# A change to a kernel

A Trainium2 kernel in raw Bass. Each change is traced through the code before it is run; then its result is given, and at the end why.

## The inputs

From the reference program:

~~~python
kernel_name = 'mk_flamingo_gated_d2_seqx_r4_5016f5'
~~~

The reference program's inputs, by name, type and shape:

~~~text
x: float32 [8, 256, 512]
ctx_2048: float32 [8, 256, 512]
g_xattn: float32 [2]
g_ffn: float32 [2]
L0_xattn_Wh: float32 [4, 128, 128]
L0_xattn_wg_w: float32 [512, 512]
L0_xattn_wo_w: float32 [512, 512]
L0_xattn_gn_gamma: float32 [512]
L0_xattn_gn_beta: float32 [512]
L0_ffn_W_up: float32 [512, 512]
L0_ffn_W_down: float32 [512, 512]
L0_ffn_W_gate: float32 [8, 512]
L0_ffn_W_expert: float32 [512, 512]
L1_ffn_w_gate: float32 [512, 64]
L1_ffn_w_shared_up: float32 [512, 256]
L1_ffn_w_shared_down: float32 [128, 512]
L1_ffn_w_up: float32 [64, 512, 128]
L1_ffn_w_down: float32 [64, 64, 512]
~~~

## The kernel

This version passes the check below. Parts that the changes do not touch are left out, as marked.

~~~python
from contextlib import ExitStack
import numpy as np
import concourse.bass as bass
from concourse import mybir
F32 = mybir.dt.float32
BF16 = mybir.dt.bfloat16
U32 = mybir.dt.uint32
ALU = mybir.AluOpType
ACT = mybir.ActivationFunctionType
AX = mybir.AxisListType
P = 128
NB, S, D = 8, 256, 512
T = S // P
NT = NB * T
KC = D // P
# ... lines 16 to 24 left out
SH = 128
# ... lines 26 to 42 left out
def build(nc, io, out):
# ... lines 44 to 50 left out
    with ExitStack() as outer:
        def sem(name):
            return outer.enter_context(nc.semaphore(name))
        def sb(name, shape, dt=F32, ctx=outer):
            return ctx.enter_context(nc.sbuf_tensor(name, shape, dt))
# ... lines 56 to 66 left out
        with ExitStack() as mid:
# ... lines 68 to 73 left out
            wsu = sb("wsu", [P, KC, 2 * SH], ctx=mid)
# ... lines 75 to 90 left out
            banks = mid.enter_context(nc.psum_tensor("banks", [P, 2 * KC, D], F32))
# ... lines 92 to 134 left out
def setup_and_scores(nc, io, outer, mid, v):
# ... lines 136 to 139 left out
    sb = lambda n, s, d=F32: mid.enter_context(nc.sbuf_tensor(n, s, d))
    put, banks = v["put"], v["banks"]
    mask = put("mask", [P, T, H0, S], 0)
    cT = [put(f"a_cT{u}", [P, KC, S], 8 + 4 * u) for u in range(2)]
# ... lines 144 to 152 left out
    gates = sb("gates", [P, 4])
# ... lines 154 to 171 left out
    v.update(a_done=at_done, a_stored=stored, a_q_mm=q_mm, a_tanh=tg_done, a_consts=consts_ok, a_const=pool_c, a_v_ok=v_ok)
    def sync(sp):
# ... lines 174 to 180 left out
        def load_ctx(b, u):
            sp.dma_start(cT[u][:, :, :], io["ctxT"][bass.ds(b, 1), :, :].rearrange("o p (k s) -> (o p) k s", k=KC)).then_inc(cT_in[u], 16)
# ... lines 183 to 192 left out
        sp.dma_start(gates[:, :], io["gates"]).then_inc(gates_in, 16)
# ... lines 194 to 233 left out
    def scalar(act):
        act.preload_act_table(ACT.Exp)
        act.wait_ge(gram_mm, 1)
        nc.scalar.activation(gram[:, :, :], pX[:, 0:H0 * P].rearrange("p (h e) -> p h e", h=H0), ACT.Copy).then_inc(gram_ok, 1)
        A = nc.scalar.activation
        def turned(i, u, c):
# ... lines 240 to 242 left out
            A(xnT[u][:, :, :], pX[:, :].rearrange("p (k s) -> p k s", k=KC), ACT.Copy).then_inc(xT_ok, 1)
        def valued(i, u):
            act.wait_ge(v_mm, at(i, u))
            A(val[u][:, :, :], pY[:, :].rearrange("p (t d) -> p t d", t=T), ACT.Copy).then_inc(v_ok, 1)
        def queried(i, u):
            act.wait_ge(q_mm, at(i, u))
            A(qT[:, :, :], pX[:, :].rearrange("p (k s) -> p k s", k=KC), ACT.Copy).then_inc(q_ok, 1)
        turned(0, 0, 0)
        act.wait_ge(gates_in, 16)
        A(tg_x[:, :], gates[:, 0:2], ACT.Tanh).then_inc(tg_done, 1)
        A(tg_f[:, :], gates[:, 2:4], ACT.Tanh).then_inc(tg_done, 1)
# ... lines 254 to 263 left out
    def vector(dve):
# ... lines 265 to 300 left out
        for j, part in enumerate(computed):
            dve.wait_ge(sc_chain, 2 + j)
            nc.vector.scalar_tensor_tensor(out=part(mask), in0=part(AT), scalar=-1.0, in1=part(AT), op0=ALU.mult, op1=ALU.max).then_inc(at_done, 1)
        for j, part in enumerate(computed):
            dve.wait_ge(at_done, 1 + j)
            nc.vector.tensor_scalar(part(AT), part(mask), 1.0, None, ALU.max).then_inc(at_done, 1)
        dve.wait_ge(at_done, 4)
    def tensor(pe):
        mm = nc.tensor.matmul
# ... lines 310 to 312 left out
        for h in range(H0):
            last = mm(pX[:, h * P:(h + 1) * P], whT[:, h, :], whT[:, h, :], start=True, stop=True)
        last.then_inc(gram_mm, 1)
        pe.wait_ge(zero_set, 1)
        for k in range(3):
            mm(pS[k][:, :], zeros[:, 0:P], zeros[:, :], start=True, stop=False, skip_group_check=True)
# ... lines 319 to 326 left out
        def values(i, u):
# ... lines 328 to 331 left out
            for t in range(T):
                for h in range(H0):
                    last = mm(pY[:, t * D + h * P:t * D + (h + 1) * P], cT[u][:, h, t * P:(t + 1) * P], wh[:, h, :], start=True, stop=True)
            last.then_inc(v_mm, 1)
        def queries(i, u):
            pe.wait_ge(xT_ok, at(i, u))
            for h in range(H0):
                last = mm(pX[:, h * S:(h + 1) * S], gram[:, h, :], xnT[u][:, h, :], start=True, stop=True)
            last.then_inc(q_mm, 1)
        def scores(i, u):
            for h in range(H0):
                mm(pS[h // 2][:, (h % 2) * S:(h % 2 + 1) * S], cT[u][:, h, 0:P], qT[:, h, :], start=False, stop=False, skip_group_check=True)
                last = mm(pS[2][:, h * P:(h + 1) * P], cT[u][:, h, P:S], qT[:, h, P:S], start=False, stop=False, skip_group_check=True)
# ... lines 345 to 363 left out
        for k in range(3):
            last = mm(pS[k][:, :], zeros[:, 0:P], zeros[:, :], start=False, stop=True, skip_group_check=True)
# ... lines 366 to 368 left out
F.out0+0 T.S0+1 T.sum1a+2 T.sum1b+2 F.stats+0 T.V4+2 F.norm+0 T.V5+2 T.V6+2 T.Q7+2 F.out1+0 T.S1+1 T.sum1c+2 F.gateA+0 T.add0+2 F.turnA+0 F.turnB+0
R.x0+3 T.S2+1 T.V7+2 T.Z1+2 T.A1+2 R.acc+2 T.add1+2 T.cT+1 F.next+0 F.gateB+0 T.S3+1 T.P0+1 R.stats+2 F.x1a+0 R.keep+2 T.S4+1 T.M0+1 F.x1b+0 T.Q0+1
R.turnA+2 R.norm+2 F.stats2+0 R.turnB+2 F.norm2+0 T.Q1+1 T.V0+1 F.turn2A+0 F.turn2B+0 R.gates+2 T.S5+1 R.top+2 F.best+0 F.mix+0 R.x1+3 T.S6+1 F.upA+0
T.S7+1 F.upB+0 T.Q2+1 F.weight+0 T.P1+1 F.expert0+0 F.expert1+0 R.slots+2 T.sum0a+1 R.x2+3 T.M1+1 R.weigh+2 T.Q3+1 F.down0+0 F.keys+0 R.pos+2 R.x3+3
T.Q4+1 F.down1+0 T.Q5+1 T.sum0b+1 T.sum0c+1 T.V1+1 T.V2+1 F.stats3+0 T.Z0+1 T.V3+1 F.norm3+0 T.A0+1 T.Q6+1
""".split()]
STEPS = 7
ENDING = [(u.split("/")[0], int(u.split("/")[1])) for u in """
F.out0/7 R.x0/4 T.S0/6 F.out1/7 T.sum1a/5 F.stats/7 T.add0/5 T.S1/6 F.norm/7 F.gateA/7 T.Q7/5 T.cT/6 T.sum1b/5 F.turnA/7 T.V4/5 T.sum1c/5 T.V5/5
T.S2/6 F.turnB/7 F.gateB/7 T.S3/6 T.P0/6 T.Z1/5 T.V6/5 R.x1/4 T.V7/5 T.S4/6 T.add1/5 T.A1/5 T.M0/6 R.stats/5 F.x1a/7 T.Q0/6 F.x1b/7 T.Q1/6 R.norm/5
# ... lines 379 to 389 stand in the diff
LB = NB - 1
LATE = (3, 4, 5, 6)
UPS = tuple(c for c in range(NB) if c not in LATE)
RELEASES = {
    "F.out0": ("n_ok", 2, 1), "F.out1": ("n_ok", 2, 2), "F.turnA": ("yT_ok", 2, 1), "F.turnB": ("yT_ok", 2, 2),
    "F.gateA": ("zT_ok", 2, 1), "F.gateB": ("zT_ok", 2, 2), "F.x1a": ("x1_ok", 2, 1), "F.x1b": ("x1_ok", 2, 2),
    "F.turn2A": ("x2T_ok", 2, 1), "F.turn2B": ("x2T_ok", 2, 2), "F.mix": ("mix_ok", 2, 2),
    "F.upA": ("uT_ok", 2, 1), "F.upB": ("uT_ok", 2, 2), "F.expert0": ("e_ok", 2, 1), "F.expert1": ("e_ok", 2, 2),
    "F.down0": ("x2_ok", 2, 1), "F.down1": ("x2_ok", 2, 2),
    "T.M0": ("mrow_ok", 2, 1), "T.M1": ("mrow_ok", 2, 2), "T.Z0": ("sums_ok", 2, 1), "T.Z1": ("sums_ok", 2, 2),
    "R.turnA": ("x4T_ok", 2, 1), "R.turnB": ("x4T_ok", 2, 2), "R.gates": ("mark_ok", 1, 1), "R.pos": ("route_ok", 1, 1),
    "L.M1": ("mrow_ok", 2, 2), "L.Z0": ("sums_ok", 2, 1), "L.V4": ("sums_ok", 2, 2),
# ... lines 402 to 411 stand in the diff
    units[units.index(("F.gateA", 0))] = ("G.gateA", 0)
    units[units.index(("F.gateB", 0))] = ("G.gateB", 0)
    units.insert(units.index(("F.out1", 0)) + 1, ("G.second", 0))
    early = {("F.x1b", 0): (("G.out0", 1), ("G.out1", 1)), ("F.weight", 0): (("F.stats", 1), ("F.norm", 1)),
             ("F.norm3", 0): (("F.turnA", 1), ("F.turnB", 1), ("F.gateA", 1))}
    moved = [(f"F.{n}", 1) for n in ("out0", "out1", "stats", "norm", "turnA", "turnB", "gateA")]
    units = [u for unit in units if unit not in moved for u in (unit, *early.get(unit, ()))]
    return [("G.first", 0)] + units + ENDING
SCHEDULE = schedule()
def occupants():
    placed, holder, last, kept, lent = {}, [None] * (NW + 1), -1, None, False
    free = lambda old, c: (RELEASES[old][0], RELEASES[old][1] * c + RELEASES[old][2])
    for name, b in SCHEDULE:
# ... lines 425 to 427 left out
        elif name == "L.S7b":
            holder[0:2] = [(name, b)] * 2
            last, lent = NW - 1, False
        elif name in RELEASES:
            if (name, b) in CHOSEN:
                slot = CHOSEN[name, b]
# ... lines 434 to 441 left out
            if name == "L.V4":
                kept = (name, b)
        elif name in ("T.A1", "L.A1"):
            kept = None
    return placed
def quad_holders():
    held, lent, waits = ("n_ok", 4), None, {}
    for name, b in SCHEDULE:
        if name in PIECES:
            i, _, _, halved = PIECES[name]
            waits[name, b] = lent if halved else held
            if halved:
                lent = ("mx_ok", 8 * b + i + 1)
            else:
                held = ("mx_ok", 8 * b + i + 1)
# ... lines 457 to 474 left out
def main_loop(nc, io, outer, mid, v):
    sem = lambda n: outer.enter_context(nc.semaphore(n))
    sb = lambda n, s, d=F32: mid.enter_context(nc.sbuf_tensor(n, s, d))
    ident, ident16, ones32, ones16, before16 = (v[n] for n in "ident ident16 ones32 ones16 before16".split())
    mhalf, iota_e, place_e, tg_x, tg_f, AT = (v[n] for n in "mhalf iota_e place_e tg_x tg_f AT".split())
    wg, wo, wupT, wdnT, wmix, wg1, wsu, wsd = (v[n] for n in "wg wo wupT wdnT wmix wg1 wsu wsd".split())
# ... lines 481 to 483 left out
    put, banks, at_done, stored, consts_ok = (v[n] for n in "put banks a_done a_stored a_consts".split())
# ... lines 485 to 489 left out
    acc = [put(f"r_acc{u}", [P, T, D], 64 + 4 * u) for u in range(2)]
# ... lines 491 to 494 left out
    norm = put("f_norm", [P, T, D], 93)
# ... lines 496 to 498 left out
    cT = put("b_cT", [P, KC, S], 109)
    rsum = put("t_rsum", [P, D], 113)[:, :]
    nrT = [put(f"r_nrT{b}", [P, KC, S], 81 + 4 * b) for b in range(len(UPS) - 1)]
# ... lines 502 to 518 left out
    raw = [t[:, 0:2, :].rearrange("p k s -> p (k s)") for t in nrT + [normRT]]
    stR, mvR, vepsR, rstdR = sb("r_st", [P, T, 6]), sb("r_mv", [P, T, 2]), sb("r_veps", [P, T]), sb("r_rstd", [P, T])
    top = sb("r_top", [P, T, 8])
# ... lines 522 to 536 left out
    def bank(name, b):
        return work[WORK[name, b][0]]
# ... lines 539 to 541 left out
    W = {}
# ... lines 543 to 553 left out
        W[name] = sem("b_" + name)
# ... lines 555 to 569 left out
    def sync(sp):
# ... lines 571 to 573 left out
        def t_values(b):
            since(sp, W["pv_mm"], 8 * b)
            sp.dma_start(cT[:, :, :], io["ctxT"][b, :, :].rearrange("p (k s) -> p k s", k=KC)).then_inc(W["cT_in"], 16)
# ... lines 577 to 597 left out
        def r_acc(b):
            sp.wait_ge(W["x3_ok"], 2 * b + 2)
            sp.dma_start(acc_d[b * T:(b + 1) * T, :, :].rearrange("t p d -> p t d"), acc[b % 2][:, :, :]).then_inc(W[f"accst{b % 2}"], 16)
# ... lines 601 to 603 left out
        def shared_rows(b):
            sp.wait_ge(W["x1_ok"], 2 * NB)
            sp.wait_ge(W["nr_kept"], 16 * (UPS[-2] + 1))
            for k, c in enumerate(UPS[:-1]):
                sp.dma_start(nrT[k][:, :, :], nrT_d[c, :, :].rearrange("p (k s) -> p k s", k=KC)).then_inc(W["nr_in"], 16)
# ... lines 609 to 613 left out
    def gpsimd(pool):
# ... lines 615 to 624 left out
            def stage(b):
                pool.wait_ge(W["f_var"], nth_norm(b, k))
                g_.tensor_tensor(rstdF[:, :], vepsF[:, :], mhalf[:, :], ALU.pow).then_inc(W["f_rstd_ok"], 1)
# ... lines 628 to 632 left out
            def stage(b):
                pool.wait_ge(W["r_var"], last(b, t))
                g_.tensor_tensor(rstdR[:, t:t + 1], vepsR[:, t:t + 1], mhalf[:, t:t + 1], ALU.pow).then_inc(W["r_rstd_ok"], 1)
# ... lines 636 to 655 left out
        def add(g):
            def stage(b):
                pool.wait_ge(W["att_ok"], 2 * b + g + 1)
                since(pool, W[f"accst{b % 2}"], 16 * (b // 2))
                g_.tensor_tensor(acc[b % 2][:, g, :], xs[b % 2][:, g, :], att[:, :], ALU.add).then_inc(W["x3_ok"], 1)
# ... lines 661 to 666 left out
            def stage(b):
                if n == 0:
                    pool.wait_ge(W["route_ok"], b + 1)
                    if b == 0:
                        pool.wait_ge(W["xs_zero"], 16 * PAIRS)
                per = T * TOPK // 4
                for j in range(n * per, (n + 1) * per):
                    send_row(b, j // TOPK, j % TOPK)
            return stage
        def last_rows(t, first, end):
            def stage(b):
                pool.wait_ge(W["route_ok"], last(b, t))
                for k in range(first, end):
                    send_row(b, t, k)
            return stage
        steps({"R.stats": r_rsqrt, "F.stats": f_rsqrt(1), "F.stats2": f_rsqrt(2), "F.stats3": f_rsqrt(3),
               "T.add0": add(0), "T.add1": add(1), "T.sum0a": sum_up(0, 1), "T.sum0b": sum_up(0, 2), "T.sum0c": sum_up(0, 3),
               "L.sum0a": sum_up(0, 1), "L.sum0b": sum_up(0, 2), "L.sum0c": sum_up(0, 3),
               "T.sum1a": sum_up(1, 1), "T.sum1b": sum_up(1, 2), "T.sum1c": sum_up(1, 3),
               "R.x0": send_rows(0), "R.x1": send_rows(1), "R.x2": send_rows(2), "R.x3": send_rows(3),
               "L.stats0": last_rsqrt(0), "L.stats1": last_rsqrt(1),
               "L.rows0a": last_rows(0, 0, 4), "L.rows0b": last_rows(0, 4, TOPK), "L.rows1": last_rows(1, 0, TOPK)})
    def scalar(act):
        A = nc.scalar.activation
        act.wait_ge(consts_ok, 5)
        def f_affine(half):
            def stage(b):
                if b == 0:
                    act.wait_ge(v["gate_in"], 16 * 3)
                act.wait_ge(W["nT_mm"], 2 * b + half + 1)
                p = halves(bank(f"F.turn{'AB'[half]}", b))
                for j in range(2):
                    k = 2 * half + j
                    done = A(hT[:, k, :], p[:, j, :], ACT.Identity, bias=beta[:, k:k + 1], scale=gamma[:, k:k + 1])
                done.then_inc(W["yT_ok"], 1)
            return stage
        def f_turn2(half):
            def stage(b):
                act.wait_ge(W["x2T_mm"], 2 * b + half + 1)
                A(normT[:, 2 * half:2 * half + 2, :], halves(bank(f"F.turn2{'AB'[half]}", b)), ACT.Copy).then_inc(W["x2T_ok"], 1)
            return stage
        def f_best(b):
            act.wait_ge(W["gap_ok"], b + 1)
            p = halves(bank("F.mix", b))
            for t in range(T):
                done = A(p[:, t, 0:1], m8[:, t, 0:1], ACT.Exp, bias=m8[:, t, 1:2], scale=-1.0)
            done.then_inc(W["egap_ok"], 1)
        def f_up(half):
            def stage(b):
                act.wait_ge(W["up_mm"], 2 * b + half + 1)
                A(hT[:, 2 * half:2 * half + 2, :], halves(bank(f"F.up{'AB'[half]}", b)), ACT.Relu).then_inc(W["uT_ok"], 1)
            return stage
        def rows_of(g):
            def stage(b):
                act.wait_ge(W["mT_mm"], 2 * b + g + 1)
                A(mrow[g][:, :], bank(f"{'TL'[b == LB]}.M{g}", b)[:, :].bitcast(BF16)[:, 0:D], ACT.Copy).then_inc(W["mrow_ok"], 1)
            return stage
        def exps(s):
            g, n = s // KC, s % KC
            def stage(b):
                e = 8 * b + s
                since(act, W["pv_mm"], e - NP + 1)
                before = 2 * b + g - 1
                since(act, W["sum_ok"], 3 * before + (1, 1, 2, 3)[n])
                act.wait_ge(W["st_mm"], e + 1)
                A(probs[s % NP][:, :, :], quad[:, :, :], ACT.Exp, scale=SCALE1).then_inc(W["exp_ok"], 1)
            return stage
        def last_exps(n):
            def stage(b):
                act.wait_ge(W["pv_mm"], 8 * b - NP + n + 1)
                if n >= KC:
                    act.wait_ge(W["sum_ok"], 3 * nth_sum(b, 0) + (1, 1, 2, 3)[n - KC])
                act.wait_ge(W["st_mm"], 8 * b + n + 1)
                A(probs[n % NP][:, :, :], quad[:, :, :], ACT.Exp, scale=SCALE1).then_inc(W["exp_ok"], 1)
            return stage
        def keep(g):
            def stage(b):
                act.wait_ge(W["pv_mm"], 8 * b + 4 * g + 4)
                since(act, W["x3_ok"], 2 * b + g)
                A(att[:, :], pV[:, :], ACT.Copy).then_inc(W["kept_ok"], 1)
            return stage
        def r_turn(half):
            def stage(b):
                act.wait_ge(W["x4T_mm"], 2 * b + half + 1)
                since(act, W["nr_kept"], 16 * b)
                A(normRT[:, 2 * half:2 * half + 2, :], halves(bank(f"R.turn{'AB'[half]}", b)), ACT.Copy).then_inc(W["x4T_ok"], 1)
            return stage
        def r_exps(part):
            def stage(b):
                each, ts, n = tiles(b, part)
                act.wait_ge(W["top_ok"], n)
                A(etop[:, ts, :], top[:, ts, :], ACT.Exp, scale=-1.0).then_inc(W["etop_ok"], 1)
                act.wait_ge(W["etop_ok"], 2 * n - 1)
                A(etop[:, ts, :], etop[:, ts, :], ACT.Identity, bias=ones32[:, 0:1]).then_inc(W["etop_ok"], 1)
            return stage
        def last_turn(t):
            def stage(b):
                act.wait_ge(W["x4T_mm"], 2 * b + t + 1)
                act.wait_ge(W["nr_kept"], 16 * b)
                A(normRT[:, :, t * P:(t + 1) * P], bank(f"L.turn{t}", b)[:, :].rearrange("p (k s) -> p k s", k=KC), ACT.Copy).then_inc(W["x4T_ok"], 1)
# ... lines 767 to 772 left out
        def clearing(stage, when):
            def both(b):
                stage(b)
                if when(b) and fills:
                    clear(*fills.pop(0))
            return both
        stages = {"F.turnA": f_affine(0), "F.turnB": f_affine(1), "F.turn2A": f_turn2(0), "F.turn2B": f_turn2(1), "F.best": f_best,
                  "F.upA": f_up(0), "F.upB": f_up(1), "T.M0": rows_of(0), "T.M1": rows_of(1), "T.V3": keep(0), "T.V7": keep(1),
                  "R.turnA": r_turn(0), "R.turnB": r_turn(1), "R.pos": r_exps(None),
                  "L.M0": rows_of(0), "L.M1": rows_of(1), "L.V3": keep(0), "L.K1": keep(1),
                  "L.V7": lambda b: keep(1)(b) if b == LB else None}
        for t in range(T):
            stages[f"L.turn{t}"] = last_turn(t)
            stages[f"L.pos{t}"] = r_exps(t)
        for s in range(NG * KC):
            stages[f"T.Q{s}"] = exps(s)
            stages[f"L.Q{s}"] = last_exps(s)
        for name in ("F.turnA", "F.turnB", "F.turn2A", "F.turn2B", "F.best", "F.upA", "F.upB"):
            stages[name] = clearing(stages[name], lambda b: b > 0)
        for name in ["T.M0", "T.M1"] + [f"T.Q{s}" for s in range(NG * KC)]:
            stages[name] = clearing(stages[name], lambda b: b < 2)
# ... lines 794 to 803 stand in the diff
        V = nc.vector
        done = {"f": 0, "t": 0, "r": 0}
        dve.wait_ge(v["a_tanh"], 2)
        dve.wait_ge(consts_ok, 5)
        def link(stream, ins):
            s = W[stream + "_chain"]
            done[stream] += 1
            ins.then_inc(s, 1)
            dve.wait_ge(s, done[stream])
        def moments(stream, st, mv, veps, ok):
# ... lines 814 to 823 left out
        def f_norm(b):
# ... lines 825 to 827 left out
            for t in range(T):
                V.tensor_scalar(norm[:, t, :], out_bank(t, b)[:, :], mvF[:, t, 0:1], rstdF[:, t:t + 1],
                                ALU.subtract, ALU.mult).then_inc(W["n_ok"], 1)
        def f_gate(half):
            def stage(b):
                dve.wait_ge(W["yT_ok"], 2 * b + half + 1)
                dve.wait_ge(W["gate_mm"], 2 * b + half + 1)
                V.scalar_tensor_tensor(out=zT[:, 2 * half:2 * half + 2, :], in0=halves(quad[:, G - 1 - half, :] if b == 0 else bank(f"F.gate{'AB'[half]}", b)), scalar=0.0,
                                       in1=hT[:, 2 * half:2 * half + 2, :], op0=ALU.max, op1=ALU.mult).then_inc(W["zT_ok"], 1)
            return stage
        def f_res1(t):
            def stage(b):
                dve.wait_ge(W["x1_mm"], 2 * b + t + 1)
                if t == 0:
                    dve.wait_ge(W["x_in"], 16 * (b + 1))
                V.scalar_tensor_tensor(out=xs[b % 2][:, t, :], in0=bank(f"F.x1{'ab'[t]}", b)[:, :], scalar=tg_x[:, 0:1],
                                       in1=xin[:, t, :], op0=ALU.mult, op1=ALU.add).then_inc(W["x1_ok"], 1)
# ... lines 845 to 851 left out
        def f_norm2(b):
            dve.wait_ge(W["f_rstd_ok"], nth_norm(b, 2))
            for t in range(T):
                V.tensor_scalar(norm[:, t, :], xs[b % 2][:, t, :], mvF[:, t, 0:1], rstdF[:, t:t + 1],
                                ALU.subtract, ALU.mult).then_inc(W["x2n_ok"], 1)
        def f_best(b):
            dve.wait_ge(W["lg_mm"], b + 1)
            p = halves(bank("F.mix", b))
# ... lines 860 to 862 left out
        def f_weight(b):
            dve.wait_ge(W["egap_ok"], b + 1)
            x, p = xs[b % 2], halves(bank("F.mix", b))
# ... lines 866 to 871 left out
        def f_expert(t):
            def stage(b):
                x = xs[b % 2]
                dve.wait_ge(W["ex_mm"], 2 * b + t + 1)
                V.scalar_tensor_tensor(out=x[:, t, MIX:D], in0=bank(f"F.expert{t}", b)[:, 0:D - MIX], scalar=rw[:, t:t + 1],
                                       in1=x[:, t, MIX:D], op0=ALU.mult, op1=ALU.add).then_inc(W["e_ok"], 1)
            return stage
        def f_down(t):
            def stage(b):
                x = xs[b % 2]
                dve.wait_ge(W["dn_mm"], 2 * b + t + 1)
                dve.wait_ge(W["mix_ok"], 2 * b + t + 1)
                dve.wait_ge(W["e_ok"], 2 * b + t + 1)
                V.scalar_tensor_tensor(out=x[:, t, :], in0=bank(f"F.down{t}", b)[:, :], scalar=tg_f[:, 0:1], in1=x[:, t, :],
                                       op0=ALU.mult, op1=ALU.add).then_inc(W["x2_ok"], 1)
# ... lines 887 to 898 left out
        def maxima(n):
            g, m = n // KC, n % KC
            def stage(b):
                dve.wait_ge(W["s_mm"], 8 * b + n + 1)
                if m == 0:
                    since(dve, W["nmp_ok"], 2 * b + g - 1)
                V.tensor_reduce(nmx[g][:, m, :], quad[:, :, :], axis=AX.X, op=ALU.max, negate=True).then_inc(W["mx_ok"], 1)
            return stage
        def last_maxima(name):
            i, n, qs, halved = PIECES[name]
            g, m = n // KC, n % KC
            def stage(b):
                dve.wait_ge(W["s_mm"], 8 * b + i + 1)
                V.tensor_reduce(nmx[g][:, m, qs], (pair_b if halved else quad)[:, :, :], axis=AX.X, op=ALU.max, negate=True).then_inc(W["mx_ok"], 1)
            return stage
        def parts(g):
            def stage(b):
                dve.wait_ge(W["mx_ok"], 8 * b + (KC * (g + 1) if b < LB else (5, 13)[g]))
                dve.wait_ge(W["zero_ok"], 1)
                since(dve, W["mT_mm"], 2 * b + g)
                link("t", V.tensor_copy(nmp[:, :, :, 0], nmx[g][:, :, :]))
                link("t", V.tensor_tensor(nmr[:, 0, :, :], nmx[g][:, :, :], nmp[:, :, :, 0], ALU.subtract))
                link("t", V.tensor_copy(nmp[:, :, :, 1], nmr[:, 0, :, :]))
                link("t", V.tensor_tensor(nmr[:, 1, :, :], nmr[:, 0, :, :], nmp[:, :, :, 1], ALU.subtract))
                V.tensor_copy(nmp[:, :, :, 2], nmr[:, 1, :, :]).then_inc(W["nmp_ok"], 1)
            return stage
        def attended(g):
            def stage(b):
# ... lines 927 to 930 left out
                z = bank(f"{'TL'[b == LB]}.Z{g}" if by_pool(b, g) else f"L.V{KC * g}", b)
# ... lines 932 to 941 left out
        def last_add(g):
            def stage(b):
                dve.wait_ge(W["att_ok"], 2 * b + g + 1)
                dve.wait_ge(W[f"accst{b % 2}"], 16 * (b // 2))
                V.tensor_tensor(acc[b % 2][:, g, :], xs[b % 2][:, g, :], att[:, :], ALU.add).then_inc(W["x3_ok"], 1)
# ... lines 947 to 954 left out
            def stage(b):
                dve.wait_ge(W["x3_ok"], 2 * b + t + 1)
                link("r", V.bn_stats(stR[:, t, :], acc[b % 2][:, t, :]))
                link("r", V.bn_aggr(mvR[:, t, :], stR[:, t, :]))
                V.tensor_scalar(vepsR[:, t:t + 1], mvR[:, t, 1:2], LN_EPS, None, ALU.add).then_inc(W["r_var"], 1)
# ... lines 960 to 963 left out
            def stage(b):
                dve.wait_ge(W["r_rstd_ok"], last(b, t))
                if t == 0:
                    dve.wait_ge(W[f"xscat{b % 2}"], 16 * T * TOPK * (b // 2))
                    dve.wait_ge(W["x4T_mm"], 2 * b)
                V.tensor_scalar(normR[b % 2][:, t, 0:D], acc[b % 2][:, t, :], mvR[:, t, 0:1], rstdR[:, t:t + 1],
                                ALU.subtract, ALU.mult).then_inc(W["x4n_ok"], 1)
                if t == 0:
                    next_tokens(b)
# ... lines 973 to 982 left out
        def r_top(part):
            def stage(b):
# ... lines 985 to 988 left out
                gates = lambda t: bank("R.gates", b) if part is None else bank(f"L.gates{t}", b)
# ... lines 990 to 1038 left out
            def stage(b):
                each, ts, n = tiles(b, part)
                dve.wait_ge(W["etop_ok"], 2 * n)
                link("r", V.reciprocal(sig[:, ts, :], etop[:, ts, :]))
                link("r", V.tensor_reduce(wsum[:, 0, ts], sig[:, ts, 0:TOPK], axis=AX.X, op=ALU.add))
                link("r", V.reciprocal(wsum[:, 1, ts], wsum[:, 0, ts]))
                for t in each:
                    V.tensor_scalar(comb_all[:, b * T + t, :], sig[:, t, 0:TOPK], wsum[:, 1, t:t + 1], tg_f[:, 1:2], ALU.mult, ALU.mult)
            return stage
        stages = {"G.gateA": f_gate(0), "G.gateB": f_gate(1), "F.stats": f_stats, "F.norm": f_norm, "F.stats2": f_stats2, "F.norm2": f_norm2, "F.best": f_best, "F.weight": f_weight,
                  "F.stats3": f_stats3, "F.norm3": f_norm3, "T.P0": parts(0), "T.P1": parts(1), "T.A0": attended(0), "T.A1": attended(1),
                  "R.stats": r_stats, "R.norm": r_norm, "R.top": r_top(None), "R.slots": r_slots(None), "R.weigh": r_weigh(None),
                  "L.P0": parts(0), "L.P1": parts(1), "L.A0": attended(0), "L.A1": attended(1)}
        for t in range(T):
# ... lines 1053 to 1057 left out
            stages[f"L.stats{t}"] = last_stats(t)
            stages[f"L.norm{t}"] = last_norm(t)
            stages[f"L.top{t}"] = r_top(t)
            stages[f"L.slots{t}"] = r_slots(t)
            stages[f"L.weigh{t}"] = r_weigh(t)
        for n in range(KC * NG):
            stages[f"T.S{n}"] = maxima(n)
        for name in PIECES:
            stages[name] = last_maxima(name)
        steps(stages)
    def tensor(pe):
        mm, tr = nc.tensor.matmul, nc.tensor.transpose
        def open_bank(name, b):
            k, before = WORK[name, b]
            if before:
                pe.wait_ge(W[before[0]], before[1])
            return work[k]
# ... lines 1075 to 1085 left out
        def by_rows(dst, lhs, w, t, ready=None, first=0):
            for k in range(KC):
                if ready and k % 2 == 0:
                    pe.wait_ge(ready, first + k // 2)
                ins = mm(dst, lhs[:, k, t * P:(t + 1) * P], w[:, k, :], start=(k == 0), stop=(k == KC - 1))
            return ins
        def by_features(dst, w, rhs, half, ready=None, first=0):
            for j in range(2):
                o = 2 * half + j
                for k in range(KC):
                    if ready and j == 0 and k % 2 == 0:
                        pe.wait_ge(ready, first + k // 2)
                    ins = mm(dst[:, j * S:(j + 1) * S], w[:, k, o * P:(o + 1) * P], rhs[:, k, :], start=(k == 0), stop=(k == KC - 1))
            return ins
        def f_out(s):
            def stage(b):
# ... lines 1102 to 1107 left out
                dst = quad[:, s, :] if b == 1 else open_bank(f"F.out{s}", b)
                for h in range(H0):
                    for t in range(T):
                        ins = mm(dst[:, h * P:(h + 1) * P], AT[:, t, h, s * P:(s + 1) * P],
# ... lines 1112 to 1114 left out
        def f_turn(half):
            def stage(b):
                transposes(open_bank(f"F.turn{'AB'[half]}", b), norm, half, W["n_ok"], 2 * b + 1).then_inc(W["nT_mm"], 1)
            return stage
        def f_gate(half):
            def stage(b):
                if half == 0:
                    pe.wait_ge(W["xnT_in"], 16 * (b + 1))
                by_features(open_bank(f"F.gate{'AB'[half]}", b), wg, xnT, half).then_inc(W["gate_mm"], 1)
# ... lines 1124 to 1130 left out
        def f_x1(t):
            def stage(b):
                if b == 0:
                    pe.wait_ge(v["wo_in"], 16)
                by_rows(open_bank(f"F.x1{'ab'[t]}", b)[:, :], zT, wo, t, W["zT_ok"], 2 * b + 1).then_inc(W["x1_mm"], 1)
            return stage
        def f_turn2(half):
            def stage(b):
                transposes(open_bank(f"F.turn2{'AB'[half]}", b), norm, half, W["x2n_ok"], 2 * b + 1).then_inc(W["x2T_mm"], 1)
            return stage
        def f_mix(b):
            if b == 0:
                pe.wait_ge(v["ffn_in"], 16 * 3)
            dst = halves(open_bank("F.mix", b))
# ... lines 1145 to 1147 left out
        def f_up(half):
            def stage(b):
                if b == 0:
                    pe.wait_ge(v["ffn_in"], 16 * 3)
                by_features(open_bank(f"F.up{'AB'[half]}", b), wupT, normT, half, W["x2T_ok"], 2 * b + 1).then_inc(W["up_mm"], 1)
            return stage
        def f_expert(t):
            def stage(b):
                pe.wait_ge(W["x2T_ok"], 2 * b + 2)
                by_rows(open_bank(f"F.expert{t}", b)[:, 0:D - MIX], normT, wmix[:, :, D // 2:EX], t).then_inc(W["ex_mm"], 1)
            return stage
        def f_down(t):
            def stage(b):
                by_rows(open_bank(f"F.down{t}", b)[:, :], hT, wdnT, t, W["uT_ok"], 2 * b + 1).then_inc(W["dn_mm"], 1)
            return stage
        def scores(n):
            g, m = n // KC, n % KC
            def stage(b):
                if m == 0:
                    pe.wait_ge(W["q_ok"], 2 * b + g + 1)
                if n == 0:
                    pe.wait_ge(W[f"key_in{b % 2}"], 16 * (b // 2 + 1))
                open_quad(f"T.S{n}", b)
                for q in range(G):
                    r = slice(q * HD, (q + 1) * HD)
                    ins = mm(quad[:, q, :], qry[b % 2][r, g, m * P:(m + 1) * P], key[b % 2][r, g, :], start=True, stop=True)
                ins.then_inc(W["s_mm"], 1)
            return stage
        def last_scores(name):
            i, n, qs, halved = PIECES[name]
            g, m = n // KC, n % KC
            def stage(b):
                if n in (0, KC):
                    pe.wait_ge(W["q_ok"], 2 * b + g + 1)
                if i == 0:
# ... lines 1183 to 1188 stand in the diff
                open_quad(name, b)
                dst = pair_b if halved else quad
                for q in range(qs.start, qs.stop):
                    r = slice(q * HD, (q + 1) * HD)
                    ins = mm(dst[:, q - qs.start, :], qry[b % 2][r, g, m * P:(m + 1) * P], key[b % 2][r, g, :], start=True, stop=True)
                ins.then_inc(W["s_mm"], 1)
            return stage
        def last_weighted(s):
            g, n = s // KC, s % KC
            def stage(b):
# ... lines 1199 to 1201 left out
                z = open_bank(f"L.V{s}", b) if n == 0 else bank(f"L.V{KC * g}", b)
                for q in range(G):
                    r = (g * G + q) * HD
                    mm(pV[q * HD:(q + 1) * HD, :], cT[:, n, r:r + HD], probs[s % NP][:, q, :], start=(n == 0), stop=(n == KC - 1))
                for q in range(G):
                    ins = mm(z[q * HD:(q + 1) * HD, :], ones32[:, :], probs[s % NP][:, q, :], start=(n == 0), stop=(n == KC - 1))
                ins.then_inc(W["pv_mm"], 1)
            return stage
        def rows_of(g):
            def stage(b):
                pe.wait_ge(W["nmp_ok"], 2 * b + g + 1)
                dst = open_bank(f"{'TL'[b == LB]}.M{g}", b)[:, :].bitcast(BF16)
                for m in range(KC):
                    ins = tr(dst[:, m * P:(m + 1) * P], nmp[:, m, :, :].rearrange("p h k -> p (h k)"), ident16[:, :])
                ins.then_inc(W["mT_mm"], 1)
            return stage
        def shifted(s):
            g, n = s // KC, s % KC
            def stage(b):
                if n == 0:
                    pe.wait_ge(W["mrow_ok"], 2 * b + g + 1)
                open_quad(f"{'TL'[b == LB]}.Q{s}", b)
                for q in range(G):
                    r = slice(q * HD, (q + 1) * HD)
                    mm(quad[:, q, :], key[b % 2][r, g, n * P:(n + 1) * P], qry[b % 2][r, g, :], start=True, stop=False)
                for q in range(G):
                    r = slice(q * HD, q * HD + 3)
                    ins = mm(quad[:, q, :], ones16[r, :], mrow[g][r, :], start=False, stop=True)
                ins.then_inc(W["st_mm"], 1)
            return stage
        def weighted(s):
            g, n = s // KC, s % KC
            def stage(b):
                pe.wait_ge(W["exp_ok"], 8 * b + s + 1)
                if s == 0:
                    pe.wait_ge(W["cT_in"], 16 * (b + 1))
                if n == 0:
                    since(pe, W["kept_ok"], 2 * b + g)
                for q in range(G):
                    r = (g * G + q) * HD
                    ins = mm(pV[q * HD:(q + 1) * HD, :], cT[:, n, r:r + HD], probs[s % NP][:, q, :], start=(n == 0), stop=(n == KC - 1))
                ins.then_inc(W["pv_mm"], 1)
            return stage
        def sums(g):
            def stage(b):
                dst = open_bank(f"{'TL'[b == LB]}.Z{g}", b)
                pe.wait_ge(W["sum_ok"], 3 * nth_sum(b, g) + 3)
                for q in range(G):
                    ins = mm(dst[q * HD:(q + 1) * HD, :], ones32[:, :], psum0[:, q, :], start=True, stop=True)
                ins.then_inc(W["z_mm"], 1)
            return stage
        def r_turn(half):
            def stage(b):
                if b == 0:
                    pe.wait_ge(v["route_in"], 16 * 3)
                transposes(open_bank(f"R.turn{'AB'[half]}", b), normR[b % 2], half, W["x4n_ok"], 2 * b + 1).then_inc(W["x4T_mm"], 1)
            return stage
        def r_gates(b):
            pe.wait_ge(W["x4T_ok"], 2 * b + 2)
            dst = open_bank("R.gates", b)
# ... lines 1262 to 1264 left out
        def last_turn(t):
            def stage(b):
                pe.wait_ge(W["x4n_ok"], 2 * b + t + 1)
                dst = open_bank(f"L.turn{t}", b)
                for k in range(KC):
                    ins = tr(dst[:, k * P:(k + 1) * P], normR[b % 2][:, t, k * P:(k + 1) * P], ident[:, :])
                ins.then_inc(W["x4T_mm"], 1)
            return stage
        def last_gates(t):
            def stage(b):
                pe.wait_ge(W["x4T_ok"], 2 * b + t + 1)
                by_rows(open_bank(f"L.gates{t}", b)[:, 0:E1], normRT, wg1, t).then_inc(W["gt_mm"], 1)
            return stage
        def last_pos(t):
            def stage(b):
                pe.wait_ge(W["m_ok"], last(b, t))
                dst = open_bank(f"L.pos{t}", b)
                mm(dst[:, 0:E1], before16[:, :], chosen16[:, t, :], start=True, stop=False)
                if t == 1:
                    mm(dst[:, 0:E1], ones16[:, :], chosen16[:, 0, :], start=False, stop=False)
                mm(dst[:, 0:E1], ones16[:, :], cum16[b % 2][:, :], start=False, stop=True).then_inc(W["pos_mm"], 1)
# ... lines 1286 to 1296 stand in the diff
            dst = open_bank("R.pos", b)
            for t in range(T):
                mm(dst[:, t * E1:(t + 1) * E1], before16[:, :], chosen16[:, t, :], start=True, stop=False)
                if t == 1:
                    mm(dst[:, t * E1:(t + 1) * E1], ones16[:, :], chosen16[:, 0, :], start=False, stop=False)
                ins = mm(dst[:, t * E1:(t + 1) * E1], ones16[:, :], cum16[b % 2][:, :], start=False, stop=True)
            ins.then_inc(W["pos_mm"], 1)
        stages = {"G.first": first_gate, "G.second": second_gate, "F.mix": f_mix, "T.M0": rows_of(0), "T.M1": rows_of(1), "T.Z0": sums(0), "T.Z1": sums(1),
                  "R.gates": r_gates, "R.pos": r_pos, "L.M0": rows_of(0), "L.M1": rows_of(1)}
        for t in range(T):
            c = "AB"[t]
            stages[f"F.out{t}"] = stages[f"G.out{t}"] = f_out(t)
            stages[f"F.turn{c}"] = f_turn(t)
            stages[f"F.gate{c}"] = f_gate(t)
            stages[f"F.x1{'ab'[t]}"] = f_x1(t)
            stages[f"F.turn2{c}"] = f_turn2(t)
            stages[f"F.up{c}"] = f_up(t)
            stages[f"F.expert{t}"] = f_expert(t)
            stages[f"F.down{t}"] = f_down(t)
            stages[f"R.turn{c}"] = r_turn(t)
            stages[f"L.turn{t}"] = last_turn(t)
# ... lines 1318 to 1324 stand in the diff
            stages[f"T.S{n}"] = scores(n)
            stages[f"T.Q{n}"] = stages[f"L.Q{n}"] = shifted(n)
            stages[f"T.V{n}"] = weighted(n)
        for name in PIECES:
            stages[name] = last_scores(name)
        steps(stages)
    v.update(W=W, quad=quad, work=work, pV=pV, xg=xg, eo=eo, xT=xT, e_acc=e_acc, diag=diag, shT=shT, raw=raw)
    return dict(sync=sync, gpsimd=gpsimd, scalar=scalar, vector=vector, tensor=tensor)
def ring_turns(banks, tiles, halves):
    fills = []
# ... lines 1335 to 1343 left out
    before = {f: (copied(*fills[i - banks]), halves * fills[i - banks][1] + fills[i - banks][2] + 1)
              for i, f in enumerate(fills) if i >= banks}
# ... lines 1346 to 1350 left out
def experts(nc, io, out, outer, mid, v):
# ... lines 1352 to 1355 left out
    sb = lambda n, s, d=F32: mid.enter_context(nc.sbuf_tensor(n, s, d))
    ident, comb_all = v["ident"], v["comb_all"]
    xs_d, y_d, acc_d, w_in = v["xs_d"], v["y_d"], v["acc_d"], v["w_in"]
    wu, wd, both = pair_weights(v)
# ... lines 1360 to 1364 left out
    W, xg, eo, xT, acc, diag, shT, wsd, raw, tg_f = (v[n] for n in "W xg eo xT e_acc diag shT wsd raw tg_f".split())
    xT = xT + [v["AT"]]
    lateT = [xT[(PAIRS - 3 + n // 2) % 3][:, n % 2, :, :] for n in range(len(LATE))]
    wsu, nrT_d = v["wsu"], v["nrT_d"]
# ... lines 1369 to 1372 left out
    slot_of, before = ring_turns(len(ring), HC, HT)
# ... lines 1374 to 1385 left out
    def sync(sp):
# ... lines 1387 to 1395 left out
        def load_acc():
            sp.wait_ge(W["shT_ok"], len(UPS))
# ... lines 1398 to 1400 left out
            sp.dma_start(acc[:, acc_slot(first):acc_slot(NT - 1) + 1, :], acc_d[first:NT, :, :].rearrange("i p d -> p i d")).then_inc(W["acc_in"], 16)
# ... lines 1402 to 1442 left out
    def scalar(act):
        A = nc.scalar.activation
        def turned(p, e):
            act.wait_ge(T_mm, HC * p + HT * e + 1)
            since(act, up_mm[e], p - 2)
            A(xT[p % 3][:, e, :, 0:P], ring[slot_of["turn", p, e, 0]][:, :].rearrange("p (k s) -> p k s", k=KC), ACT.Copy).then_inc(xA_ok, 1)
        def gated(p, e):
            act.wait_ge(up_mm[e], p + 1)
            since(act, h_ok, 2 * p - 1 + e)
            A(gate[e * HE:(e + 1) * HE, :], pU[e][(1 - e) * HE:(2 - e) * HE, 0:CAP], ACT.Silu).then_inc(gate_ok[e], 1)
        def evicted(p, t):
# ... lines 1454 to 1456 left out
            A(eo[p % OB][:, t, :], ring[slot_of["down", p, t, 0]][:, :], ACT.Copy).then_inc(oA_ok, 1)
# ... lines 1458 to 1460 left out
        def shared_silu(b):
            act.wait_ge(W["raw_ok"], b + 1)
            A(shT[:, UPS[b], :], raw[b][:, S:2 * S], ACT.Silu).then_inc(W["es_ok"], 1)
# ... lines 1464 to 1484 left out
        def late_silu(n):
            act.wait_ge(late_mm, n + 1)
            A(shT[:, LATE[n], :], pU[n % 2][:, S:2 * S], ACT.Silu).then_inc(late_act, 1)
# ... lines 1488 to 1490 left out
        for i in range(NT):
# ... lines 1492 to 1494 left out
            act.dma_start(out.rearrange("b (t p) d -> (b t) p d", p=P)[i, :, :], acc[:, acc_slot(i), :]).then_inc(out_st, 16)
        act.wait_ge(out_st, 16 * NT)
    def vector(dve):
# ... lines 1498 to 1555 left out
        for i in range(NT):
# ... lines 1557 to 1570 left out
            V.tensor_tensor(acc[:, acc_slot(i), :], acc[:, acc_slot(i), :], pD[i % HC][:, :], ALU.add).then_inc(part_ok, 1)
    def tensor(pe):
        mm, tr = nc.tensor.matmul, nc.tensor.transpose
# ... lines 1574 to 1588 left out
        def up(p, e):
# ... lines 1590 to 1608 left out
        for p in range(2):
            for e in range(2):
                transpose(p, e)
                if p == 0 and e == 1:
# ... lines 1613 to 1616 left out
                    pe.wait_ge(W["raw_ok"], len(UPS))
# ... lines 1618 to 1627 left out
        def halves(i):
            j = 2 * i
            u = j % (XB + OB)
            if i == 0:
                pe.wait_ge(W["shT_ok"], len(UPS))
# ... lines 1633 to 1667 left out
def kernel(x, ctx_2048, g_xattn, g_ffn, L0_xattn_Wh, L0_xattn_wg_w, L0_xattn_wo_w, L0_xattn_gn_gamma,
# ... lines 1669 to 1675 left out
    arrays = {
# ... lines 1677 to 1679 left out
        "gates": c(np.concatenate([np.tile(a(g_xattn)[None, :], (P, 1)), np.tile(a(g_ffn)[None, :], (P, 1))], axis=1)),
# ... lines 1681 to 1702 left out
~~~

## The check

Each version is built for the chip and then run in the instruction-level simulator with its race detector on. The run must end, and the outputs must be finite and agree with the reference within bounds. A version can fail by a data race, a semaphore race, a deadlock, NaN or inf, wrong values, a read of memory that it has not written, or a refusal by the build. The simulator fills memory that was never written with NaN and refuses most reads of bytes that still belong to an earlier tile.

## Change 1, to the kernel above

~~~diff
--- before.py
+++ after.py
@@ -379,11 +379,12 @@
 F.stats2/7 T.V0/6 R.turnA/5 R.turnB/5 T.V1/6 F.norm2/7 T.S5/6 F.turn2A/7 F.turn2B/7 R.gates/5 T.S6/6 F.keys/7 F.mix/7 R.top/5 F.best/7 T.S7/6 T.P1/6
 F.upA/7 T.Q2/6 F.weight/7 F.upB/7 F.expert0/7 T.Q3/6 T.M1/6 R.x2/4 R.weigh/5 F.expert1/7 T.sum0a/6 R.pos/5 T.V2/6 T.sum0b/6 T.Q4/6 R.keep/5 L.load/7 R.slots/5
 F.down0/7 T.sum0c/6 T.Q5/6 F.down1/7 T.Q6/6 T.V3/6 T.Z0/6 T.Q7/6 F.stats3/7 R.x3/4 F.norm3/7 T.A0/6 L.V4/6 L.S0/7 L.S1a/7 T.add0/6 R.x0/5 L.V5/6 L.S2/7 L.S1b/7
-L.V6/6 R.x1/5 L.S3/7 L.V7/6 T.cT/7 L.more/7 L.P0/7 L.M0/7 L.K1/6 L.Q0/7 T.A1/6 L.S4a/7 R.x2/5 T.add1/6 L.S4b/7 L.Q1/7 L.V0/7 R.x3/5 R.stats/6 L.S5a/7
-L.sum0a/7 L.Q2/7 L.S5b/7 L.V1/7 R.norm/6 L.S6a/7 L.sum0b/7 L.Q3/7 R.turnA/6 L.S6b/7 L.V2/7 L.S7a/7 L.sum0c/7 R.turnB/6 L.V3/7 L.S7b/7 R.gates/6
-R.acc/5 R.acc/6 R.keep/6 L.P1/7 L.M1/7 R.top/6 L.Z0/7 L.Q4/7 R.pos/6 R.slots/6 R.x0/6 L.A0/7 R.weigh/6 L.add0/7 L.stats0/7 R.x1/6 L.Q5/7 L.V4/7 L.norm0/7
-R.x2/6 L.Q6/7 L.V5/7 L.turn0/7 L.Q7/7 L.gates0/7 L.top0/7 L.V6/7 R.x3/6 L.pos0/7 L.slots0/7 L.V7/7 L.up0/7 L.A1/7 L.up1/7 L.add1/7 L.stats1/7 L.rows0a/7
-L.rows0b/7 L.norm1/7 L.turn1/7 L.gates1/7 L.top1/7 L.pos1/7 L.slots1/7 L.rows1/7 L.weigh0/7 L.weigh1/7 L.up2/7 L.up3/7 F.next/7
+L.V6/6 R.x1/5 L.S3/7 L.V7/6 T.cT/7 L.more/7 L.up0a/7 L.up0b/7 L.P0/7 L.M0/7 L.K1/6 L.up0c/7 L.up0d/7 L.Q0/7 T.A1/6 L.S4a/7 R.x2/5 T.add1/6 L.up1a/7 L.up1b/7
+L.S4b/7 L.Q1/7 L.V0/7 R.x3/5 R.stats/6 L.S5a/7 L.sum0a/7 L.up1c/7 L.Q2/7 L.S5b/7 L.up1d/7 L.V1/7 L.S6a/7 R.norm/6 L.sum0b/7 L.Q3/7 L.S6b/7 L.V2/7
+R.turnA/6 L.S7a/7 L.sum0c/7 L.V3/7 R.turnB/6 L.S7b/7 R.gates/6 R.acc/5 R.acc/6 R.keep/6 L.P1/7 L.M1/7 R.top/6 L.Z0/7 L.Q4/7 R.pos/6 R.slots/6 R.x0/6
+L.A0/7 R.weigh/6 L.add0/7 L.stats0/7 R.x1/6 L.Q5/7 L.V4/7 L.norm0/7 R.x2/6 L.Q6/7 L.V5/7 L.turn0/7 L.Q7/7 L.gates0/7 L.top0/7 L.V6/7 R.x3/6 L.pos0/7
+L.slots0/7 L.V7/7 L.up2/7 L.A1/7 L.add1/7 L.stats1/7 L.rows0a/7 L.rows0b/7 L.norm1/7 L.turn1/7 L.gates1/7 L.top1/7 L.pos1/7 L.slots1/7 L.rows1/7
+L.weigh0/7 L.weigh1/7 L.up3/7 F.next/7
 """.split()]
 NW = 3
 NP = 4
@@ -402,10 +403,12 @@
     "L.turn0": ("x4T_ok", 2, 1), "L.turn1": ("x4T_ok", 2, 2), "L.gates0": ("mark_ok", 1, 1), "L.gates1": ("mark_ok", 1, 2),
     "L.pos0": ("route_ok", 1, 1), "L.pos1": ("route_ok", 1, 2), "L.M0": ("mrow_ok", 2, 1), "L.S7b": ("mx_ok", 8, 13),
 } | {f"L.up{c}": ("raw_ok", 0, c + 1) for c in range(len(UPS))}
+PARTED = (0, 1)
+RELEASES |= {f"L.up{c}a": RELEASES.pop(f"L.up{c}") for c in PARTED}
 PIECES = {name: (i, n, slice(2 * half, 2 * half + 2) if halved else slice(0, G), halved) for i, (name, n, half, halved) in enumerate((
     ("L.S0", 0, 0, False), ("L.S1a", 1, 0, True), ("L.S2", 2, 0, False), ("L.S1b", 1, 1, True), ("L.S3", 3, 0, False),
     *((f"L.S{n}{'ab'[half]}", n, half, True) for n in range(KC, 2 * KC) for half in range(2))))}
-CHOSEN = {("L.V4", 6): 2, ("L.M0", 7): 0, ("R.turnA", 6): 2, ("R.turnB", 6): 2, ("R.gates", 6): 2}
+CHOSEN = {("L.V4", 6): 2, ("L.up0a", 7): 1, ("L.M0", 7): 0, ("L.up1a", 7): 2, ("R.turnA", 6): 2, ("R.turnB", 6): 2, ("R.gates", 6): 2}
 QUADS = {f"{p}.{u}{n}": (s, n + 1) for u, s in (("S", "mx_ok"), ("Q", "exp_ok")) for n in range(8) for p in "TL" if p + u != "LS"}
 def schedule():
     units = [(name, s - lag) for s in range(STEPS) for name, lag in ORDER if 0 <= s - lag < NB]
@@ -794,10 +797,10 @@
         def shared_raw(c):
             def stage(b):
                 act.wait_ge(W["su_mm"], c + 1)
-                A(raw[c], bank(f"L.up{c}", b)[:, :], ACT.Copy).then_inc(W["raw_ok"], 1)
+                A(raw[c], bank(f"L.up{c}a" if c in PARTED else f"L.up{c}", b)[:, :], ACT.Copy).then_inc(W["raw_ok"], 1)
             return stage
         for c in range(len(UPS)):
-            stages[f"L.up{c}"] = shared_raw(c)
+            stages[f"L.up{c}d" if c in PARTED else f"L.up{c}"] = shared_raw(c)
         steps(stages)
         assert not fills
     def vector(dve):
@@ -1183,6 +1186,7 @@
                     pe.wait_ge(W[f"key_in{b % 2}"], 16 * (b // 2 + 1))
                 if name == "L.S4a":
                     pe.wait_ge(W["mrow_ok"], 2 * b + 1)
+                    pe.wait_ge(W["raw_ok"], 1)
                 if name == "L.S1a":
                     for s, count in WORK[name, b]:
                         pe.wait_ge(W[s], count)
@@ -1286,11 +1290,22 @@
             return stage
         def shared_up(c):
             def stage(b):
-                if c == 0:
-                    pe.wait_ge(W["nr_in"], 16 * (len(UPS) - 1))
                 if UPS[c] == LB:
                     pe.wait_ge(W["x4T_ok"], 2 * b + 2)
                 by_features(open_bank(f"L.up{c}", b), wsu, normRT if UPS[c] == LB else nrT[c], 0).then_inc(W["su_mm"], 1)
+            return stage
+        def shared_up_part(c, part):
+            j = part // 2
+            def stage(b):
+                if part == 0:
+                    if c == 0:
+                        pe.wait_ge(W["nr_in"], 16 * (len(UPS) - 1))
+                        pe.wait_ge(W["mx_ok"], 8 * b + PIECES["L.S1b"][0] + 1)
+                    open_bank(f"L.up{c}a", b)
+                for k in range(2 * (part % 2), 2 * (part % 2) + 2):
+                    ins = mm(bank(f"L.up{c}a", b)[:, j * S:(j + 1) * S], wsu[:, k, j * P:(j + 1) * P], nrT[c][:, k, :], start=(k == 0), stop=(k == KC - 1))
+                if part == 3:
+                    ins.then_inc(W["su_mm"], 1)
             return stage
         def r_pos(b):
             pe.wait_ge(W["m_ok"], b + 1)
@@ -1318,7 +1333,11 @@
             stages[f"L.gates{t}"] = last_gates(t)
             stages[f"L.pos{t}"] = last_pos(t)
         for c in range(len(UPS)):
-            stages[f"L.up{c}"] = shared_up(c)
+            if c in PARTED:
+                for part in range(4):
+                    stages[f"L.up{c}{'abcd'[part]}"] = shared_up_part(c, part)
+            else:
+                stages[f"L.up{c}"] = shared_up(c)
         stages["L.Z0"] = sums(0)
         for n in range(KC * NG):
             stages[f"L.V{n}"] = last_weighted(n) if n >= KC else weighted(n)
~~~

### Trace

1. The hunks in order:
- ENDING: adds `L.up0a..d` and `L.up1a..d` early, moves `L.up2` up to just behind `L.V7`, leaves `L.up3` late, and shifts `R.norm/6`, `R.turnA/6`, `R.turnB/6` and `L.V3/7` slightly.
- `PARTED`, `RELEASES`: `L.up0` and `L.up1` become `L.up0a` and `L.up1a`.
- `CHOSEN`: `L.up0a` gets work bank 1, `L.up1a` bank 2.
- ScalarE `shared_raw`: bank name and stage name.
- TensorE `L.S4a`: an added wait `raw_ok >= 1`.
- TensorE: the `nr_in` wait moves to `shared_up_part`, which also waits on `mx_ok`.
- TensorE stage table: four parts for c = 0 and 1.

2. Names. `UPS` is (0, 1, 2, 7), so `L.up0..3` exist. `RELEASES.pop` runs while the right side is built, then the new keys are merged, giving `L.up0a -> ("raw_ok", 0, 1)` and `L.up1a -> ("raw_ok", 0, 2)`. Parts b, c and d are not in `RELEASES`, so they take no bank. ScalarE has a stage only under `L.up0d` and `L.up1d`, which looks up `bank("L.up0a", b)`, the placed name. Every lookup has a key.

3. Arithmetic of the parts. Part 0 has j = 0, k = 0, 1; part 1 has j = 0, k = 2, 3; part 2 has j = 1, k = 0, 1; part 3 has j = 1, k = 2, 3. Destination columns are `j*S:(j+1)*S`, weights `wsu[:, k, j*P:(j+1)*P]`. `by_features` with half 0 has o = j, so the operands are the same. Each j starts at k = 0 and stops at k = 3.

4. Does the start of j = 1 harm j = 0 in the same bank? By the Trainium skill (PSUM page), a first matmul clears the written bits of the whole bank, not its data. The j = 0 sum has already received k = 3, so nothing adds to it later. For c = 1 the j = 1 group stays open from `L.up1c` over `L.Q2` and `L.S5b` to `L.up1d`. Those write quad and `pair_b`, while `L.up1a` sits in bank 2. The group's bits survive.

5. Bank 1 and the lent pair. `pair_b` is two work banks, and `holder[0:2]` at `L.S7b` shows that they are 0 and 1. Halved pieces from `L.S1a` on use them. `L.up0a` comes after `L.S1b`, whose VectorE maximum must have read the bank. `PIECES["L.S1b"][0]` is 3, so the wait is `mx_ok >= 8*7+3+1 = 60`. VectorE increments once for each of S0, S1a, S2, S1b: 57, 58, 59, 60. S3 makes 61 and is not needed, since it uses quad. The read is closed by that wait.

6. The other side: `L.S4a` writes bank 1 again. It now waits `raw_ok >= 1`, incremented by ScalarE's copy out of bank 1 in `L.up0d`. Bank 0 holds `L.M0`, covered by `mrow_ok >= 15`. Between `L.up0a` and `L.S4a` the only other unit that takes a work bank is `L.M0`, chosen as 0. Both banks are free at S4a.

7. Bank 2. Its previous holder is `L.V4/6`, with release `sums_ok >= 2*6+2 = 14`. `T.A1/6` stands before `L.up1a` in the schedule. The next chosen user is `R.turnA/6`, which should wait `raw_ok >= 2`, from `L.up1d`, listed well earlier. No other unit in `RELEASES` lies between. Part of the placement code is left out; the printed `free` and `CHOSEN` lines give these waits.

8. Counts. ScalarE runs up0d, up1d, up2, up3, raising `raw_ok` to 1, 2, 3, 4. TensorE raises `su_mm` only on part 3 for c = 0, 1, then in `shared_up` for 2, 3. `act.wait_ge(W["su_mm"], c + 1)` matches. Each semaphore has one incrementing engine, so no increment can stand in for another.

9. In-place copy. `raw[0]` is `nrT[0][:, 0:2, :]`, an operand of the matmuls. ScalarE writes it after `su_mm >= 1`, which the last of 8 matmuls raises. The skill's TensorE page says matmuls complete in program order, so all reads of `nrT[0]` are over. The same holds for `raw[1]` with `su_mm >= 2`.

10. Operand readiness. `nr_in >= 48` is awaited in part 0 of c = 0, which precedes up1 and up2 on TensorE; three loads of 16 give 48 in full. `wsu` is now read earlier, but still after batches 0 to 5 of routing; the line that loads it is left out, and the wait visible near it, `route_in` 48 at `R.turn` of b = 0, is long past. The removed `nr_in` wait in `shared_up` thus loses nothing.

11. Can TensorE block for ever on `nr_in`? `shared_rows` waits `x1_ok >= 16` (F.x1b/7, far earlier) and `nr_kept >= 48` (batches 0 to 2). `T.cT/7` on the same queue waits `pv_mm >= 56`, raised by `L.V7/6`, ahead of `L.up0a` on TensorE. The stage name that carries `shared_rows` is left out; `L.more/7`, unmoved and just ahead of `L.up0a`, fits, but this stays unproved.

12. Cross-engine order for up0. TensorE: up0a, up0b, M0, up0c, up0d, Q0, S4a. ScalarE: M0, K1/6, up0d, Q0. `L.K1/6` needs `pv_mm >= 56` and `x3_ok >= 13`, both earlier work. VectorE reaches `L.P0/7` after S3, independently of up0. So `raw_ok` 1 arrives before S4a without a cycle.

13. For up1, TensorE waits `sums_ok >= 14` after S4a. VectorE has `T.A1/6` ahead of its own S4a maximum, so it needs no later TensorE work. ScalarE's up1d comes after Q2, while TensorE issues Q2 before up1d. No cycle.

14. Reordered units. `L.V3/7` now precedes `R.turnB/6`: ScalarE's `keep(0)` waits `pv_mm >= 60` and `x3_ok >= 14`, from V3 and `T.add1/6`, both earlier. `R.norm/6` after `L.S6a` likely waits only on GpSimd's result from `R.stats/6`, which is also earlier. TensorE's turnA needs `x4n_ok >= 13`, from that norm. These remain consistent with one list order.

15. Late rotation. With up0 and up1 gone from the tail, up2 takes the next work bank after `L.pos0`, with the holder's release computed anew; `L.pos1` or another successor waits `raw_ok >= 3`, whose ScalarE stage precedes it. `L.up3` keeps `x4T_ok >= 16` before reading `normRT`. Any rotation gives a backward wait, likely.

16. Weighing: the riskiest new access is the write of up0 into bank 1, lent to the score pair. `mx_ok >= 60` closes it before and `raw_ok >= 1` after. The remaining doubt is the left-out carrier of `shared_rows` and the placement lines. The forecast is that the check is met.

Verdict before the run: it passes the check (chance of passing: 86 in 100).

### Result

The version passed the check. It also gave the right result on a Trainium2 chip.

## Why change 1 passed

A near version failed with a data race:

~~~text
PsumBankConflict: PSUM bank conflict (core 0): PE WRITE(banks) and the earlier DVE READ(banks) both use PSUM bank 5, partitions 0-31, and nothing orders them: the earlier instruction is DVE instruction #725 and engine PE is only synchronized with DVE instructions through #724.
Prior Instruction I-4507 : DVE TensorReduce wait:S[b_s_mm]>=60 out=[dt.float32@t_nmx0_set+6:[[16, 128], [1, 2]]] in=[dt.float32@banks_set+2048:[[4096, 128], [512, 2], [1, 512]]] op=AluOpType.max axis=AxisListType.X negate=True  update:S[b_mx_ok]++1
[cut]
~~~

From that version to this one:

~~~diff
--- before.py
+++ after.py
@@ -1301,4 +1301,5 @@
                     if c == 0:
                         pe.wait_ge(W["nr_in"], 16 * (len(UPS) - 1))
+                        pe.wait_ge(W["mx_ok"], 8 * b + PIECES["L.S1b"][0] + 1)
                     open_bank(f"L.up{c}a", b)
                 for k in range(2 * (part % 2), 2 * (part % 2) + 2):
~~~

The tightest place is `("L.up0a", 7): 1`: it writes work bank 1 just after that bank served as half of the score pair. The release kept by `open_bank` does not by itself cover the pair's reader.

The near version lacked only `pe.wait_ge(W["mx_ok"], 8 * b + PIECES["L.S1b"][0] + 1)`, which is 8·7+3+1 = 60. The prior instruction named is a maximum with `b_s_mm>=60`, reading two banks from element 2048 (banks 4 and 5) and writing `nmx0` at offset 6, so m = 1, q = 2, 3: `L.S1b`. The PE write to bank 5 is likely the first matmul of `L.up0a`. PE was ordered only through DVE #724, likely the `L.S2` maximum (59), which the quad wait before `L.S3` covers. With 60 awaited, the read is finished first.

Afterwards `L.S4a` waits `raw_ok` 1, and ScalarE raises it by copying the bank out. The deciding rule comes from the message and the PSUM skill page: two engines on one bank and quadrant must be ordered. The simulator pass and the correct chip result agree with it; the near version was not run on a chip.

The trace in hindsight. The forecast was right. Step 5 decided it: maxima raise 57, 58, 59, 60 and the wait of 60 covers `L.S1b`; step 6 closes the return side. Step 14's "waits only on GpSimd's result" is too narrow: the left-out lines of `r_norm` also wait for `xscat0` and for TensorE's `x4T_mm`, both raised by earlier units. Step 15's "Any rotation gives a backward wait" is too wide: the left-out placement lines skip the bank kept by `L.V4/7`, since `L.pos0` there would wait for `sums_ok` 16 from `L.A1/7`, which needs the later `L.V7/7`; its successor of `up2` is a guess about placement code not printed. Step 10 does not show the load of `wsu`, and step 11 left the carrier of `shared_rows` unproved. The pass settles for this run that none of these deadlocks or races.

To carry over. When a unit is moved into a PSUM bank that another tensor view borrows, check that its wait covers the last reader through that view, and that the borrower's next write waits for the new unit's evacuation.
